# A change to a kernel

A Trainium2 kernel in raw Bass. Each change is traced through the code before it is run; then its result is given, and at the end why.

## The inputs

From the reference program:

~~~python
kernel_name = 'mk_prb_d2_jaxref_r8_2739e7'
~~~

The reference program's inputs, by name, type and shape:

~~~text
L0_attn_hidden_states: float32 [4, 512, 256]
L0_attn_w_qkv: float32 [768, 256]
L0_attn_b_qkv: float32 [768]
L0_attn_w_out: float32 [256, 256]
L0_attn_b_out: float32 [256]
L0_ffn_gate_weight: float32 [16, 256]
L0_ffn_w_gate: float32 [16, 256, 176]
L0_ffn_w_up: float32 [16, 256, 176]
L0_ffn_w_down: float32 [16, 176, 256]
L0_ffn_ws_gate: float32 [256, 352]
L0_ffn_ws_up: float32 [256, 352]
L0_ffn_ws_down: float32 [352, 256]
L1_attn_w_qkv: float32 [384, 256]
L1_attn_b_qkv: float32 [384]
L1_attn_w_out: float32 [256, 256]
L1_attn_b_out: float32 [256]
L1_ffn_W1: float32 [7, 256, 256]
L1_ffn_Wg: float32 [7, 256, 256]
L1_ffn_W2: float32 [7, 256, 256]
L1_ffn_Ws1: float32 [256, 256]
L1_ffn_Wsg: float32 [256, 256]
L1_ffn_Ws2: float32 [256, 256]
L1_ffn_gate_w: float32 [256, 7]
L1_ffn_gate_b: float32 [7]
L1_ffn_biases: float32 [7]
~~~

## The kernel

This version passes the check below. Parts that the changes do not touch are left out, as marked.

~~~python
import concourse.bass as bass
from concourse import mybir
from contextlib import ExitStack
P = 128
B, S, H = 4, 512, 256
T = B * S
TT = T // P
KH = H // P
QT = S // P
E0, TOP0, F0, FS0 = 16, 4, 176, 352
E1, TOP1, F1 = 7, 3, 256
NE, TOP, F = (E0, E1), (TOP0, TOP1), (F0, F1)
NPAIR = tuple(-(-(T * k // P + e - 1) // 2) for e, k in zip(NE, TOP))
PAD = 4 * P
ROWS = tuple(-(-2 * n * P // PAD) * PAD for n in NPAIR)
HX = H + 2
WD = 2 * KH * P + H
# ... lines 18 to 20 left out
WE1 = KH * 2 * WD
NCH1 = (E1 + 1) * KH
# ... lines 23 to 26 left out
AW1 = KH * (H + 2 * NG * HD) + KH * H + KH * (E1 + 1)
NJ = T // P
CF0 = P + 1 + E0 * E0 + E1 * E1 + R
# ... lines 30 to 32 left out
BF = 6 + 3 + 2 * E1 + 2 * H
def program(nc, x_in, aw0_in, aw1_in, ws0_in, moe0_in, moe1_in, pad_in, const_in, bias_in, out):
# ... lines 35 to 37 left out
    with ctx:
# ... lines 39 to 43 left out
        SM, M = 4096, 6688
# ... lines 45 to 70 left out
        def areas(l, cols):
            e, k = NE[l], TOP[l]
            shapes = {"r8": [TT, 8], "m8": [TT, 8], "i8": [TT, 8], "fi": [TT, k], "oh": [TT, k, e], "mask": [TT, e],
                      "tmp": [TT, k, e], "scan0": [25, e], "scan1": [25, e], "base": [TT, e], "cmpb": [2 * NPAIR[l] * e]}
# ... lines 75 to 81 left out
        wexp = [place("wexp0", M, [P, E0 * WE0], f32r), place("wexp1", M, [P, E1 * WE1], f32r)]
        ws_raw = place("ws_raw", M, [P, NFS0, WD])
        w_shared = [[place(f"wsh0_{f}", work0 + 2 * WD * f, [P, 2, WD], f32r) for f in range(NFS0)],
                    [place(f"wsh1_{f}", c, [P, 2, WD], f32r) for f, c in enumerate((xt1 + 8192, on1 + 4104))]]
        stage0 = place("stage0", stg0, [P, 3, WR0])
        stage1 = place("stage1", M + 34912, [P, 4, WD])
# ... lines 88 to 110 left out
        before, ones = const[:, CF0:CF0 + P], const[:, CF0 + P:CF0 + 2 * P]
# ... lines 112 to 118 left out
        gate_b, route_b = bias[:, 9:9 + E1], bias[:, 9 + E1:9 + 2 * E1]
        bo = [bias[:, BF - (2 - i) * H:BF - (1 - i) * H] for i in range(2)]
# ... lines 121 to 142 left out
        (w1_hi, w1_lo), _ = attention_weights(1, AW1, H + 2 * NG * HD, E1 + 1)
# ... lines 144 to 170 left out
        s_dve, s_xb, s_ve, s_rt = sem("s_dve"), sem("s_xb"), sem("s_ve"), sem("s_rt")
        s_xn, s_xnT, s_xh, s_xl = sem("s_xn"), sem("s_xnT"), sem("s_xh"), sem("s_xl")
# ... lines 173 to 176 left out
        a_cx, a_ch, a_cl, a_o, a_y = (sem(n) for n in ("a_cx", "a_ch", "a_cl", "a_o", "a_y"))
        f_gu, f_s, f_h, f_hi, f_lo, f_dn, f_y = (sem(n) for n in ("f_gu", "f_s", "f_h", "f_hi", "f_lo", "f_dn", "f_y"))
# ... lines 179 to 183 left out
        m_raw, m_whi, m_wlo, m_ps = [sem(f"m_raw{i}") for i in range(4)], sem("m_whi"), sem("m_wlo"), sem("m_ps")
# ... lines 185 to 189 left out
        def pairs(l, n):
            return n + l * NPAIR[0]
        def pairs_by_two(l, step, n):
            return step * (n + l * (NPAIR[0] // 2))
# ... lines 194 to 202 left out
            return 2 * (n + l * TOP0)
        def sums(l, b):
            return b if l == 0 else B - 1 + b
        b_pj, b_kv, b_hi, b_lo, b_vt, b_va = (sem(n) for n in ("b_pj", "b_kv", "b_hi", "b_lo", "b_vt", "b_va"))
        b_qd, b_kd, b_sn, b_mx = (sem(n) for n in ("b_qd", "b_kd", "b_sn", "b_mx"))
        b_m1, b_m2, b_mt, b_qm, b_st, b_ex = (sem(n) for n in ("b_m1", "b_m2", "b_mt", "b_qm", "b_st", "b_ex"))
        b_km = sem("b_km")
        b_pv, b_ot, b_ox, b_rc, b_on, b_nt = (sem(n) for n in ("b_pv", "b_ot", "b_ox", "b_rc", "b_on", "b_nt"))
        b_nh, b_nl, b_o, b_y = (sem(n) for n in ("b_nh", "b_nl", "b_o", "b_y"))
        xg = [nc.dram_tensor(f"xg{l}", (ROWS[l], HX), f32, kind="Internal").ap() for l in range(2)]
        yk = [nc.dram_tensor(f"yk{l}", (TOP[l] * T + PAD, H), f32, kind="Internal").ap() for l in range(2)]
        block = ctx.enter_context(nc.Block())
        SPLIT_A0, SPLIT_A1 = 1, 3
        BY_DVE = (5, 6, 7, 8, 10, 12, 14, 15)
        def low_ready(engine, e):
            if e in BY_DVE:
# ... lines 219 to 224 stand in the diff
            return ((0, 2), (3, 0), (6, 7), (4, 5))[b][k] if layer == 1 else 2 * b + k
        def routes(b, s):
            return isinstance(b, int) and b == 0 and s == NG
        def turns(s, following):
            never = QT * R
            if s == NG + 1:
                return {"maxima": 1, "project": never, "values": 4, "outputs": 14}
            if following and NG - 3 <= s < NG:
                return {"maxima": 1, "project": 13, "values": never, "outputs": 11}
            return {"maxima": 1, "project": never, "values": never, "outputs": 14}
        @block.sync
        def _(sp):
            for b in range(B):
                sp.dma_start(x[:, b * QT:(b + 1) * QT, :],
                             x_in[b * S:(b + 1) * S, :].rearrange("(p t) h -> p t h", t=QT)).then_inc(s_x[b], 16)
            sp.dma_start(const[:], const_in).then_inc(s_c, 16)
# ... lines 241 to 244 left out
            for l in range(2):
                n = ROWS[l] // PAD
                sp.dma_start(xg[l].rearrange("(n p) h -> n p h", p=PAD),
                             pad_in[l * PAD:(l + 1) * PAD, :].unsqueeze(0).broadcast_to([n, PAD, HX])).then_inc(m_init, 16)
# ... lines 249 to 269 left out
            for j in range(2, NPAIR[0]):
                load_pair(0, j)
                for e in more.get(j, ()):
# ... lines 273 to 279 left out
            for i in range(2):
                sp.wait_ge(m_st[i], pairs_by_two(0, 32, NPAIR[0] // 2))
# ... lines 282 to 304 left out
                    sp.wait_ge(b_qm, u - 1)
                else:
                    sp.wait_ge(b_km, u + 1)
                sp.dma_start(qs[u % 2][0:24 * R, :].bitcast(f32),
                             qc[g % 4 * 32:g % 4 * 32 + 32, g // 4].bitcast(f32)).then_inc(b_qd, 16)
            for u in range(B * NG):
                stack_keys(u)
                stack_queries(u)
            def load_weights(n):
                if n >= 4:
                    sp.wait_ge(m_wlo, n - 3)
                sp.dma_start(stage1[:, n % 4, :], moe1_in[n * P:(n + 1) * P, :]).then_inc(m_raw[n % 4], 16)
            for n in range(4):
                load_weights(n)
            sp.wait_ge(m_scat, scattered(1, 16 * TT * TOP1))
# ... lines 320 to 330 stand in the diff
                sp.wait_ge(m_st[i], pairs_by_two(1, 32, len(range(i, NPAIR[1], 2))))
            for b in range(B):
                for k in range(TOP1):
                    load_results(1, b, k)
            for b in range(B):
                sp.wait_ge(f_y, batches(1, b + 1))
                sp.wait_ge(m_fin, b + 1)
                sp.dma_start(out[b * S:(b + 1) * S, :].rearrange("(p t) h -> p t h", t=QT),
                             x[:, b * QT:(b + 1) * QT, :]).then_inc(s_out, 16)
            sp.wait_ge(s_out, 16 * B)
        @block.gpsimd
        def _(pool):
            nc.gpsimd.memset(zero[:, 0:1], 0.0).then_inc(s_zero, 1)
            nc.gpsimd.memset(zero[:, 1:2], -0.5).then_inc(s_zero, 1)
            pool.wait_ge(s_zero, 2)
            def high(o, i):
                return nc.gpsimd.tensor_tensor(o, i, zero[:, 0:1].broadcast_to([P, i.shape[1]]), ALU.add)
            def root(layer, b):
                pool.wait_ge(s_ve, layer * B + b + 1)
                nc.gpsimd.tensor_tensor(rs[:, 2, b * QT:(b + 1) * QT], rs[:, 0, b * QT:(b + 1) * QT],
# ... lines 351 to 360 stand in the diff
                    pool.wait_ge(m_slot, layers(l, 1))
                    pool.wait_ge(m_init, 2 * 16)
                    pool.wait_ge(s_xn, (l + 1) * TT)
                if t == 0:
                    if k:
                        pool.wait_ge(m_scat, scattered(l, 16 * TT * k))
                    def column(n):
                        return xn[l][:, :, H + n:H + n + 1].rearrange("p t o -> p (t o)")
                    nc.gpsimd.tensor_tensor(column(0), token, choice[:, k:k + 1].broadcast_to([P, TT]), ALU.add).then_inc(m_dc, 1)
                    high(column(1), wk[l][:].rearrange("p (t k) -> p t k", k=TOP[l])[:, :, k]).then_inc(m_dc, 1)
                    pool.wait_ge(m_dc, choices(l, k + 1))
                at = t * TOP[l] + k
                nc.gpsimd.indirect_dma_start(xg[l], bass.IndirectOffsetOnAxis(ap=slot[l][:, at:at + 1], axis=0),
                                             xn[l][:, t, :], None).then_inc(m_scat, 16)
            def results(l, j):
                pool.wait_ge(m_ix, pairs(l, j + 1))
                pool.wait_ge(m_y, pairs(l, j + 1))
                for i in range(2):
                    nc.gpsimd.indirect_dma_start(yk[l], bass.IndirectOffsetOnAxis(ap=dest[:, j % 8, i:i + 1], axis=0),
                                                 yb[l][:, j % 2, i, :], None).then_inc(m_st[j % 2], 16)
            def low_expert(e):
                w, r = expert0(e), stage0[:, e % 3, :]
                pool.wait_ge(w_hi, e + 1)
                down = slice(WR0 - H, WR0)
                nc.gpsimd.tensor_tensor(w[:, down], r[:, down], w[:, down].bitcast(f32), ALU.subtract)
                nc.gpsimd.tensor_tensor(w[:, WR0:WE0], r[:, 0:WE0 - WR0], w[:, 0:WE0 - WR0].bitcast(f32),
                                        ALU.subtract).then_inc(w_pool, 1)
            def add_results(b):
                pool.wait_ge(m_yg[b], 16 * (TOP0 + TOP1))
                nc.gpsimd.tensor_tensor(yg[1][b][:, 1], yg[1][b][:, 1], yg[1][b][:, 2], ALU.add).then_inc(m_ps, 1)
            for f in range(NFS0):
                pool.wait_ge(m_wsh, f + 1)
# ... lines 393 to 399 stand in the diff
                    low_expert(early[n])
                dispatch(0, n)
            low_expert(9)
            low_expert(11)
            more = {0: (13,)}
            for j in range(NPAIR[0]):
# ... lines 406 to 440 stand in the diff
        def _(pe):
            def mm3(o, w_hi, w_lo, x_hi, x_lo, first, last):
                nc.tensor.matmul(o, w_hi, x_hi, start=first, stop=False)
                nc.tensor.matmul(o, w_hi, x_lo, start=False, stop=False)
                return nc.tensor.matmul(o, w_lo, x_hi, start=False, stop=last)
            def tokens_t(layer, b):
                pe.wait_ge(s_xn, layer * TT + (b + 1) * QT)
                for k in range(KH):
                    for t in range(QT):
                        ins = nc.tensor.transpose(psum[:, xt_bank(layer, b, k), t * P:(t + 1) * P],
                                                  xn[layer][:, b * QT + t, k * P:(k + 1) * P], ident)
                    ins.then_inc(s_xnT, 1)
            def logits(layer, b, o):
                gate_hi, gate_lo = (w0_hi[2], w0_lo[2]) if layer == 0 else (w1_hi[2], w1_lo[2])
                tok = slice(b * S, (b + 1) * S)
                for k in range(KH):
                    ins = mm3(o, gate_hi[k], gate_lo[k], xt_hi[layer][:, k, tok], xt_lo[layer][:, k, tok], k == 0, k == KH - 1)
                ins.then_inc(s_lg, 1)
            def logits_by_token(layer):
                pe.wait_ge(s_lt, (layer + 1) * B)
                for b in range(B):
                    for t in range(QT):
                        ins = nc.tensor.transpose(psum[:, 4 + b, t * P:(t + 1) * P], lt[layer][:, b, t * P:(t + 1) * P],
                                                  ident)
                ins.then_inc(s_lx, 1)
            def to_tokens(bank, y_hi, y_lo, w_hi, w_lo, first, last):
                for t in range(QT):
                    tok = slice(t * P, (t + 1) * P)
                    ins = mm3(psum[:, bank + t // 2, (t % 2) * H:(t % 2 + 1) * H], y_hi[:, tok], y_lo[:, tok],
                              w_hi, w_lo, first and t % 2 == 0, last and t % 2 == 1)
# ... lines 471 to 476 left out
            def shared_up(l, j, nf):
# ... lines 478 to 481 left out
                for c in range(2):
                    for i in range(KH):
                        col = slice((c * KH + i) * P, (c * KH + i + 1) * P)
                        ins = mm3(psum[:, 2 * c + j % 2, :], w_shared[l][f][:, 0, col], w_shared[l][f][:, 1, col],
                                  xt_hi[l][:, i, tok], xt_lo[l][:, i, tok], i == 0, i == KH - 1)
                ins.then_inc(f_gu, 1)
            def shared_down(l, j, nf):
# ... lines 489 to 492 left out
                to_tokens(6, hs_hi[l][:, j % 4, :], hs_lo[l][:, j % 4, :], w_shared[l][f][:, 0, WC:WD], w_shared[l][f][:, 1, WC:WD],
# ... lines 494 to 503 left out
            def pair_up(l, j, off):
# ... lines 505 to 508 left out
                for i in range(2):
                    o = psum[:, 2 * (j % 2) + i, 0:width]
                    for c in range(KH):
                        at = (c * width, WR0 + c * width) if l == 0 else (2 * c * WD, (2 * c + 1) * WD)
                        hi, lo = (wexp[l][:, bass.ds(off[i] + a, width)] for a in at)
# ... lines 514 to 526 left out
            def pair_down(l, j, off):
# ... lines 528 to 530 left out
                for i in range(2):
                    o = psum[:, 6, i * H:(i + 1) * H]
                    hi, lo = ([q[l][:, j % 2, i * KH + c, :] for c in range(KH)] for q in (hbh, hbl))
                    if l == 0:
                        w = [wexp[0][:, bass.ds(off[i] + a, H)] for a in (WR0 - 2 * H, WE0 - H, WR0 - H)]
# ... lines 536 to 540 left out
                    else:
                        for c in range(KH):
                            w = [wexp[1][:, bass.ds(off[i] + ((2 * c + q) * WD + 2 * F1), H)] for q in range(2)]
# ... lines 544 to 547 left out
            def experts_ready(l, j):
                for e in (2 * j, 2 * j + 1):
                    if e < NE[l]:
                        if l == 0:
                            low_ready(pe, e)
                        else:
                            pe.wait_ge(m_wlo, KH * (e + 1))
            def routed(l, banks_free):
                offs = {}
                for j in range(NPAIR[l] + 2):
                    if j == 0:
                        banks_free(4)
                        pair_t(l, 0)
                    if j + 1 < NPAIR[l]:
                        pair_t(l, j + 1)
                    if j < NPAIR[l]:
                        offs[j] = [pe.value_load(eid[0:1, 2 * j + i:2 * j + i + 1], min_val=0,
                                                 max_val=(NE[l] - 1) * (WE0, WE1)[l]) for i in range(2)]
                        experts_ready(l, j)
                        if j < 2:
                            banks_free(2 * j)
                        pair_up(l, j, offs[j])
                    if 0 <= j - 1 < NPAIR[l]:
                        hidden_t(l, j - 1)
                    if j >= 2:
                        if j == 2:
                            banks_free(6)
                        pair_down(l, j - 2, offs[j - 2])
# ... lines 576 to 591 left out
            def attention0(b, last):
                pe.wait_ge(a_lo, b * 4 + 4)
                for t in range(QT):
                    if t == 2:
                        pe.wait_ge(a_y, b + 1)
# ... lines 597 to 602 left out
                if not last:
                    project0(0, 4, b + 1, 4)
                for t in range(QT):
                    pe.wait_ge(a_p, b * QT + (t + 1))
                    if not last:
# ... lines 608 to 611 left out
                if not last:
# ... lines 613 to 619 left out
                if not last:
# ... lines 621 to 653 left out
            def after_attention0(bank):
                if bank == 2:
                    pe.wait_ge(a_y, B + 1)
            routed(0, after_attention0)
            pe.wait_ge(m_y, pairs(0, NPAIR[0]))
# ... lines 659 to 705 left out
            def stage(b, s, last, early={}):
                front, back = not (last and s == NG), s >= 1
                following = not last and s >= 1
                turn = turns(s, following)
                for i in range(QT * R):
# ... lines 711 to 718 left out
                    if i == turn["maxima"] and back:
                        if s == 2:
                            pe.wait_ge(b_on, b * NG + 1)
                        if not last and s in (NG - 2, NG - 1, NG):
# ... lines 723 to 751 left out
            def sequence(b, last):
                for s in range(2, NG + (1 if last else 2)):
                    stage(b, s, last)
                if last:
# ... lines 756 to 806 left out
            def after_outputs(bank):
                pe.wait_ge(b_y, bank // 2 + 1)
            routed(1, after_outputs)
            pe.wait_ge(m_wlo, NCH1)
            pe.wait_ge(m_h, pairs(1, NPAIR[1]))
            shared_up(1, 0, NFS1)
            shared_up(1, 1, NFS1)
            pe.wait_ge(m_y, pairs(1, NPAIR[1]))
# ... lines 815 to 819 left out
        def _(act):
            def copy(o, i):
                return nc.scalar.copy(o, i)
            def high_parts(layer, b):
                for k in range(KH):
                    act.wait_ge(s_xnT, layer * 2 * B + b * KH + k + 1)
                    copy(xt_hi[layer][:, k, b * S:(b + 1) * S], psum[:, xt_bank(layer, b, k), :]).then_inc(s_xh, 1)
            def normalised(layer, b):
                act.wait_ge(s_nm, layer * B + b + 1)
                for t in range(b * QT, (b + 1) * QT):
                    nc.scalar.activation(xn[layer][:, t, 0:H], x[:, t, :], ACT.Identity, scale=rs[:, 4, t:t + 1],
                                         bias=rs[:, 7, t:t + 1]).then_inc(s_xn, 1)
            def logits(layer, b, o):
                act.wait_ge(s_lg, layer * B + b + 1)
                copy(lt[layer][:, b, :], o).then_inc(s_lt, 1)
# ... lines 835 to 843 left out
            def high_expert(e):
                w, r = expert0(e), stage0[:, e % 3, :]
                act.wait_ge(w_raw[e % 3], 16 * (e // 3 + 1))
                copy(w[:, 0:WR0 - H], r[:, 0:WR0 - H])
                nc.scalar.activation(w[:, WR0 - H:WR0], r[:, WR0 - H:WR0], ACT.Identity, scale=upper).then_inc(w_hi, 1)
# ... lines 849 to 873 left out
            def routed(l, weights):
                pair_high(l, 0)
                for j in range(NPAIR[l] + 2):
                    if j + 1 < NPAIR[l]:
                        pair_high(l, j + 1)
                    if j < NPAIR[l]:
                        pair_silu(l, j)
                    if 0 <= j - 1 < NPAIR[l]:
                        hidden_high(l, j - 1)
                    if j >= 2:
                        pair_out(l, j - 2)
                    weights(j)
# ... lines 886 to 904 left out
            def attention0(b, last):
# ... lines 906 to 909 left out
                if not last:
                    projections(b + 1, 4)
                else:
                    high_expert(7)
# ... lines 914 to 916 left out
                if not last:
# ... lines 918 to 921 left out
                if not last:
# ... lines 923 to 925 left out
            for f in range(NFS0):
                copy(w_shared[0][f][:, 0, :], ws_raw[:, f, :]).then_inc(m_wsh, 1)
            for b in range(B):
                logits(0, b, psum[:, 2 * b, :])
            gating_exp(E0, 1, TT)
            shared(0, NFS0)
            act.wait_ge(s_c, 32)
            projections(0, 0)
            values_projected(0, 4)
            values_by_key0(0)
            act.wait_ge(m_wsl, NFS0)
            high_expert(0)
            for b in range(B - 1):
                attention0(b, False)
                if b < 2:
                    high_expert(2 * b + 1)
                    high_expert(2 * b + 2)
            act.wait_ge(a_pj, 6 * B)
            high_expert(5)
# ... lines 945 to 957 stand in the diff
            routed(0, more_experts)
            act.wait_ge(s_split, SPLIT_A1)
            for i in range(2):
                act.wait_ge(m_st[i], pairs_by_two(0, 32, NPAIR[0] // 2))
            for b in range(B):
                for k in (2, 3):
                    r = k * T + b * S
                    act.dma_start(yg[0][b][:, k], yk[0][r:r + S, :].rearrange("(p t) h -> p t h", t=QT)).then_inc(m_yg[b], 16)
            for n in range(2):
                copy(qs[n], zero[:, 0:1].broadcast_to([P, S])).then_inc(b_km, 1)
            for n in range(4):
                copy(km[n], max_rows.unsqueeze(2).broadcast_to([P, R, S])).then_inc(b_km, 1)
            def compact(n, b1, o, at):
                act.wait_ge(b_pj, b1 * 3 + (at + 1))
                if not (isinstance(b1, int) and b1 == 0):
# ... lines 973 to 990 left out
            def stage(b, s, last):
                back, following = s >= 1, not last and s >= 1
                if s >= 2:
                    outputs(b, s - 2)
                for t in range(QT):
                    if isinstance(b, int) and (b, s, t) == (0, 2, 1):
                        gating_exp(E1, 2, TT)
# ... lines 998 to 1007 left out
                if last and s == NG:
# ... lines 1009 to 1025 left out
            for b in range(1, B - 1):
                for s in range(2, NG + 2):
                    stage(b, s, False)
            for s in range(2, NG + 1):
                stage(B - 1, s, True)
            def weights_high(n):
                act.wait_ge(m_raw[n % 4], 16 * (n // 4 + 1))
                if n >= 10:
                    act.wait_ge(b_o, B)
                if n < E1 * KH:
                    o = wexp[1][:, n * 2 * WD:n * 2 * WD + WD]
                else:
                    o = w_shared[1][n - E1 * KH][:, 0, :]
                copy(o, stage1[:, n % 4, :]).then_inc(m_whi, 1)
            act.wait_ge(m_scat, scattered(1, 16 * TT * TOP1))
            for n in range(2 * B):
# ... lines 1042 to 1051 stand in the diff
            shared(1, NFS1)
        @block.vector
        def _(dve):
            v = nc.vector
            done = [0]
            def then(ins):
                done[0] += 1
                ins.then_inc(s_dve, 1)
                dve.wait_ge(s_dve, done[0])
            def moments(layer, b):
                for t in range(b * QT, (b + 1) * QT):
                    ins = v.bn_stats(st[:, t, :], x[:, t, :])
                then(ins)
                for t in range(b * QT, (b + 1) * QT):
                    ins = v.bn_aggr(mv[:, t, :], st[:, t, :])
                then(ins)
                tiles = slice(b * QT, (b + 1) * QT)
                v.tensor_scalar(rs[:, 0, tiles], mv[:, tiles, 1], EPS, None, ALU.add).then_inc(s_ve, 1)
            def root(layer, b):
                tiles = slice(b * QT, (b + 1) * QT)
                ve, r0, t1, rstd = (rs[:, i, tiles] for i in (0, 2, 3, 4))
                dve.wait_ge(s_rt, layer * B + b + 1)
                then(v.tensor_tensor(t1, r0, r0, ALU.mult))
                then(v.tensor_tensor(t1, t1, ve, ALU.mult))
                then(v.tensor_scalar(t1, t1, -0.5, 1.5, ALU.mult, ALU.add))
# ... lines 1077 to 1079 left out
            def low_parts(layer, b):
                for k in range(KH):
                    dve.wait_ge(s_xh, layer * 2 * B + b * KH + k + 1)
                    tok = slice(b * S, (b + 1) * S)
                    v.tensor_tensor(xt_lo[layer][:, k, tok], psum[:, xt_bank(layer, b, k), :], xt_hi[layer][:, k, tok].bitcast(f32),
                                    ALU.subtract).then_inc(s_xl, 1)
            def take_logits(layer, ne):
                dve.wait_ge(s_lx, layer + 1)
                logits = psum[:, 4:8, :].rearrange("p b (t e) -> p (b t) e", e=P)[:, :, 0:ne]
                if layer == 0:
                    v.tensor_copy(lg[:, :, 0:ne], logits).then_inc(s_lc, 1)
                else:
                    v.tensor_tensor(lg[:, :, 0:ne], logits, gate_b.unsqueeze(1).broadcast_to([P, TT, ne]),
                                    ALU.add).then_inc(s_lc, 1)
                dve.wait_ge(s_lc, layer + 1)
            def add_to_tokens(tiles, bank):
                return v.tensor_tensor(x[:, tiles, :], x[:, tiles, :],
                                       psum[:, bank:bank + 2, :].rearrange("p c (t h) -> p (c t) h", h=H), ALU.add)
# ... lines 1098 to 1103 left out
            def exponents(l):
                e = NE[l]
                then(v.reduce_max(mx1, lg[:, :, 0:e], AX.X))
                v.tensor_tensor(pr[:, :, 0:e], lg[:, :, 0:e], mx1.unsqueeze(2).broadcast_to([P, TT, e]),
                                ALU.subtract).then_inc(s_ex, 1)
            def mask_steps(l):
# ... lines 1110 to 1121 left out
                note(v.tensor_tensor(p, p, mx1.unsqueeze(2).broadcast_to([P, TT, e]), ALU.mult))
                yield
                noted()
                if l == 1:
                    note(v.tensor_tensor(r8[:, :, 0:e], p, route_b.unsqueeze(1).broadcast_to([P, TT, e]), ALU.add))
# ... lines 1127 to 1139 left out
                note(v.tensor_tensor(oh[:].rearrange("p t k e -> p (t k) e"),
                                     fi[:].rearrange("p t k -> p (t k)").unsqueeze(2).broadcast_to([P, TT * k, e]),
                                     numbers[:, 0:e].unsqueeze(1).broadcast_to([P, TT * k, e]), ALU.is_equal))
# ... lines 1143 to 1155 left out
            def slot_steps(l):
                e, k, q, nb = NE[l], TOP[l], rt[l], 2 * NPAIR[l]
# ... lines 1158 to 1162 left out
                for n, d in enumerate((1, 2, 4, 8)):
                    a, c = scan[n % 2], scan[(n + 1) % 2]
                    note(v.tensor_tensor(c[:, 8:25, :], a[:, 8:25, :], a[:, 8 - d:25 - d, :], ALU.add))
# ... lines 1166 to 1168 left out
                note(v.tensor_tensor(cb, cnt.unsqueeze(2).broadcast_to([P, e, NJ]),
                                     fills.unsqueeze(1).broadcast_to([P, e, NJ]), ALU.is_gt))
# ... lines 1171 to 1176 left out
                note(v.tensor_tensor(ce, low[l].rearrange("p (a b) -> p a b", b=e),
                                     nblk.unsqueeze(1).broadcast_to([P, e, e]), ALU.mult))
# ... lines 1179 to 1183 left out
                note(v.tensor_tensor(base[:], base[:], scan[0][:, 8:24, :], ALU.add))
                yield
                noted()
                note(v.scalar_tensor_tensor(out=base[:], in0=first_block.unsqueeze(1).broadcast_to([P, TT, e]),
                                            scalar=float(P), in1=base[:], op0=ALU.mult, op1=ALU.add))
                yield
                noted()
                note(v.tensor_tensor(tmp[:], oh[:], base[:].unsqueeze(2).broadcast_to([P, TT, k, e]), ALU.mult))
# ... lines 1192 to 1198 left out
                note(v.tensor_tensor(tmp[:], oh[:], p.unsqueeze(2).broadcast_to([P, TT, k, e]), ALU.mult))
# ... lines 1200 to 1205 left out
                if l == 1:
# ... lines 1207 to 1212 left out
                    note(v.tensor_tensor(weight, weight, sm1.unsqueeze(2).broadcast_to([P, TT, k]), ALU.mult))
# ... lines 1214 to 1216 left out
                note(v.tensor_tensor(at, blocks[0:1, 0:nb].unsqueeze(2).broadcast_to([1, nb, e]),
                                     first_block[0:1].unsqueeze(1).broadcast_to([1, nb, e]), ALU.is_ge))
# ... lines 1219 to 1223 left out
                v.tensor_scalar(eid[0:1, 0:nb], small[0:1, 0:nb], -1.0, float((WE0, WE1)[l]),
                                ALU.add, ALU.mult).then_inc(m_slot, 1)
                dve.wait_ge(m_slot, layers(l, 1))
                yield
            def shared(l, nf, between):
# ... lines 1229 to 1232 left out
                for j in range(B * nf):
# ... lines 1234 to 1239 left out
                    v.tensor_tensor(hs_lo[l][:, j % 4, :], hhs[l][:, j % 2, :], hs_hi[l][:, j % 4, :].bitcast(f32),
                                    ALU.subtract).then_inc(f_lo, 1)
# ... lines 1242 to 1249 left out
            def pair_low(l, j):
                dve.wait_ge(m_xh, pairs(l, j + 1))
                v.tensor_tensor(xbl[l][:, j % 2].rearrange("p c t -> p (c t)"), psum[:, 4, :],
                                xbh[l][:, j % 2].rearrange("p c t -> p (c t)").bitcast(f32), ALU.subtract).then_inc(m_xl, 1)
# ... lines 1254 to 1260 left out
                v.tensor_tensor(hb[l][:, :, 0:F[l]], sgb[l][:, :, 0:F[l]], g[:, :, F[l]:2 * F[l]], ALU.mult).then_inc(m_h, 1)
            def hidden_low(l, j):
                dve.wait_ge(m_hh, pairs(l, j + 1))
                v.tensor_tensor(hbl[l][:, j % 2].rearrange("p c t -> p (c t)"), psum[:, 5, :],
                                hbh[l][:, j % 2].rearrange("p c t -> p (c t)").bitcast(f32), ALU.subtract).then_inc(m_hl, 1)
            def routed(l, weights):
                pair_index(l, 0)
                pair_low(l, 0)
                for j in range(NPAIR[l] + 1):
                    if j + 1 < NPAIR[l]:
                        pair_index(l, j + 1)
                        pair_low(l, j + 1)
                    if j < NPAIR[l]:
                        pair_hidden(l, j)
                    if j >= 1:
                        hidden_low(l, j - 1)
# ... lines 1277 to 1282 stand in the diff
                    noted()
                    note(v.tensor_tensor(x[:, tiles, :], x[:, tiles, :], yg[0][b][:, k], ALU.add))
                if b:
                    dve.wait_ge(m_ps, sums(0, b))
                    noted()
                    note(add_to_tokens(tiles, bank))
# ... lines 1289 to 1294 stand in the diff
                    note(v.tensor_tensor(x[:, b * QT:(b + 1) * QT, :], x[:, b * QT:(b + 1) * QT, :], yg[1][b][:, k], ALU.add))
                    if k == 0:
                        yield
                noted()
            def projections(b1, o0):
                for n in range(4):
                    dve.wait_ge(a_hi, b1 * 4 + (n + 1))
                    v.scalar_tensor_tensor(out=qk_lo[:, n, :], in0=psum[:, o0 + n, :], scalar=bq0[:, n:n + 1],
                                           in1=qk_hi[:, n, :].bitcast(f32), op0=ALU.add, op1=ALU.subtract).then_inc(a_lo, 1)
            for b in range(B):
                dve.wait_ge(s_x[b], 16)
                moments(0, b)
                if b >= 1:
                    root(0, b - 1)
            low_parts(0, 0)
            root(0, B - 1)
            low_parts(0, 1)
            dve.wait_ge(s_wh, 1)
            v.tensor_tensor(awr[0][:, AW0:2 * AW0], raw0[:], awr[0][:, 0:AW0].bitcast(f32),
                            ALU.subtract).then_inc(s_split, 1)
            low_parts(0, 2)
            low_parts(0, B - 1)
            take_logits(0, E0)
            exponents(0)
            to_mask, to_slots = mask_steps(0), slot_steps(0)
            def routing0(j, half):
                if j < 6:
                    for _ in range(4):
                        next(to_mask, None)
                if j == 7 and half == 0:
                    place_totals(0, 4)
# ... lines 1326 to 1332 stand in the diff
            dve.wait_ge(f_y, batches(0, B))
            dve.wait_ge(s_c, 32)
            projections(0, 0)
            def values_by_key0(b1):
                for c in range(2):
                    dve.wait_ge(a_vh, b1 * 2 + (c + 1))
                    v.tensor_tensor(v_lo[:, 2 * c:2 * c + 2, :], psum[:, 6 + c, :].rearrange("p (t h) -> p t h", h=H),
                                    v_hi[:, 2 * c:2 * c + 2, :].bitcast(f32), ALU.subtract).then_inc(a_vl, 1)
            def attention0(b, last):
                for t in range(QT):
                    dve.wait_ge(a_sc, b * QT + (t + 1))
                    v.reduce_max(sm[:, 0, t:t + 1], psum[:, t, :], AX.X).then_inc(a_m, 1)
                    dve.wait_ge(a_m, b * QT + (t + 1))
                    v.tensor_scalar(sm[:, 1, t:t + 1], sm[:, 0, t:t + 1], -1.0 / 16.0, None, ALU.mult).then_inc(a_n, 1)
                for t in range(QT):
                    dve.wait_ge(a_e, b * QT + (t + 1))
# ... lines 1349 to 1356 stand in the diff
                    dve.wait_ge(a_ph, b * QT + (t + 1))
                    q = slice(t * P, (t + 1) * P)
# ... lines 1359 to 1364 stand in the diff
                    dve.wait_ge(a_ch, b * 2 + (c + 1))
                    v.tensor_tensor(c_lo[:, c, :], psum[:, c, :], c_hi[:, c, :].bitcast(f32), ALU.subtract).then_inc(a_cl, 1)
                if not last:
                    values_by_key0(b + 1)
                dve.wait_ge(a_o, b + 1)
                add_to_tokens(bass.ts(b, QT), 2).then_inc(a_y, 1)
            v.memset(sm[:, 3, 0:1], 0.0).then_inc(a_y, 1)
            values_by_key0(0)
            def low_expert(e):
                w, r = expert0(e), stage0[:, e % 3, :]
                dve.wait_ge(w_hi, e + 1)
                down = slice(WR0 - H, WR0)
                v.tensor_tensor(w[:, down], r[:, down], w[:, down].bitcast(f32), ALU.subtract)
                v.tensor_tensor(w[:, WR0:WE0], r[:, 0:WE0 - WR0], w[:, 0:WE0 - WR0].bitcast(f32),
                                ALU.subtract).then_inc(w_dve, 1)
# ... lines 1380 to 1391 stand in the diff
            combine0(0, 0)
            moments(1, 0)
            root(1, 0)
            combine0(1, 4)
            low_parts(1, 0)
            moments(1, 1)
            root(1, 1)
            def clear():
                then(v.memset(va[:], 0.0))
                v.memset(va[:, :, :, HD:HD + 1], 1.0)
                then(v.memset(mz[:].bitcast(mybir.dt.uint32), 0))
            NP = NG * QT * R
            def compact(n, b1, o, at):
                dve.wait_ge(b_hi, b1 * 3 + (at + 1))
                if n < 2:
                    v.scalar_tensor_tensor(out=qc[:, n, 2, :], in0=o, scalar=bq1[:, n:n + 1],
                                           in1=qc[:, n, 0, :].bitcast(f32), op0=ALU.add, op1=ALU.subtract).then_inc(b_lo, 1)
                else:
                    v.tensor_tensor(kc[:, 1, :], kv[:], kc[:, 0, :].bitcast(f32), ALU.subtract).then_inc(b_lo, 1)
# ... lines 1411 to 1414 left out
            def normalise(b, g):
                dve.wait_ge(b_ox, b * NG + (g + 1))
                o = psum[:, 0, :].rearrange("p (q c) -> p q c", c=32)
                v.reciprocal(rec[:].unsqueeze(2), o[:, :, HD:HD + 1]).then_inc(b_rc, 1)
                dve.wait_ge(b_rc, b * NG + (g + 1))
                v.tensor_tensor(on[:, bass.ts(b, QT), g * 32:(g + 1) * 32].rearrange("p t (r d) -> p t r d", d=HD),
                                o[:, :, 0:HD].rearrange("p (t r) d -> p t r d", r=R),
                                rec[:].rearrange("p (t r) -> p t r", r=R).unsqueeze(3).broadcast_to([P, QT, R, HD]),
                                ALU.mult).then_inc(b_on, 1)
            def stage(b, s, last, early={}):
                front, following = not (last and s == NG), not last and s >= 1
                turn = turns(s, following)
                first = isinstance(b, int) and b == 0
                for i in range(QT * R):
# ... lines 1429 to 1436 left out
                    if i == turn["maxima"] + 1 and s >= 1:
                        dve.wait_ge(b_mt, b * NG + s)
                        v.tensor_tensor(qm[(s - 1) % 2], psum[:, 0, :], qs[(s - 1) % 2].bitcast(f32),
                                        ALU.add).then_inc(b_qm, 1)
# ... lines 1441 to 1447 left out
                if front:
# ... lines 1449 to 1455 left out
                    v.scalar_tensor_tensor(out=z[:, :, :, 1], in0=m, scalar=-1.0, in1=z[:, :, :, 0].bitcast(f32),
                                           op0=ALU.mult, op1=ALU.subtract).then_inc(b_m2, 1)
# ... lines 1458 to 1469 left out
            take_logits(1, E1)
            exponents(1)
            for s in range(1, NG + 2):
                stage(0, s, False)
            for _ in to_slots1:
                pass
                pass
            for b in range(1, B - 1):
                for s in range(2, NG + 2):
                    stage(b, s, False)
            for s in range(2, NG + 1):
                stage(B - 1, s, True)
            normalise(B - 1, NG - 1)
            dve.wait_ge(m_scat, scattered(1, 16 * TT * TOP1))
            for n in range(2 * B):
                dve.wait_ge(b_nh, n + 1)
# ... lines 1486 to 1497 stand in the diff
                        yield
                    v.memset(rs[:, 7, b:b + 1], 0.0).then_inc(m_fin, 1)
                    yield
            to_tokens = all_results()
            def add_results(j, half):
                if j >= 3 and j % 2:
                    next(to_tokens, None)
            shared(1, NFS1, add_results)
            for _ in to_tokens:
                pass
def kernel(**inputs):
    import numpy as np
    import concourse.bacc as bacc
    from concourse.bass_utils import run_bass_kernel_spmd
    a = {k: np.ascontiguousarray(v) for k, v in inputs.items()}
# ... lines 1513 to 1540 left out
    experts1 = np.concatenate([a["L1_ffn_W1"], a["L1_ffn_Wg"], a["L1_ffn_W2"]], 2).reshape(E1 * KH * P, WD)
# ... lines 1542 to 1558 left out
    for e in range(E1):
        const[:, P + 1 + E0 * E0 + e * E1:P + 1 + E0 * E0 + e * E1 + e] = 1.0
    bias = np.concatenate([columns(a["L0_attn_b_qkv"]), columns(a["L1_attn_b_qkv"]),
                           np.broadcast_to(a["L1_ffn_gate_b"], (P, E1)),
                           np.broadcast_to(a["L1_ffn_biases"], (P, E1)),
                           np.broadcast_to(a["L0_attn_b_out"], (P, H)),
                           np.broadcast_to(a["L1_attn_b_out"], (P, H))], 1)
# ... lines 1566 to 1575 left out
    return r.results[0]["out_0"].reshape(B, S, H)
~~~

## The check

Each version is built for the chip and then run in the instruction-level simulator with its race detector on. The run must end, and the outputs must be finite and agree with the reference within bounds. A version can fail by a data race, a semaphore race, a deadlock, NaN or inf, wrong values, a read of memory that it has not written, or a refusal by the build. The simulator fills memory that was never written with NaN and refuses most reads of bytes that still belong to an earlier tile. The race detector takes semaphore waits and drains, with what follows from them, as order. Queue order serves between TensorE's matmuls and transposes, except in the row-tile case below; on another engine it does not order a compute instruction's write after an earlier compute instruction's read, whatever the distance. It also counts as data races, when nothing orders them, two engines on one PSUM bank and 32-partition quadrant, reads included; two matmuls from different row tiles of one tiling mode into one bank and quadrant; and two Pool instructions in which different Q7 cores both read or both write the same 16 partitions, the cores being counted from each operand's start partition. A wait on an engine's compute instruction covers its earlier compute instructions. Most reads of SBUF or PSUM bytes last written under another tensor's name are refused, padding included.

## Change 1, to the kernel above

~~~diff
--- before.py
+++ after.py
@@ -219,6 +219,11 @@
                 engine.wait_ge(w_dve, BY_DVE.index(e) + 1)
             else:
                 engine.wait_ge(w_pool, sum(n not in BY_DVE for n in range(e + 1)))
+        def chunk(n):
+            if n < E1 * KH:
+                w = wexp[1][:, n * 2 * WD:(n + 1) * 2 * WD]
+                return w[:, 0:WD], w[:, WD:2 * WD]
+            return w_shared[1][n - E1 * KH][:, 0, :], w_shared[1][n - E1 * KH][:, 1, :]
         def expert0(e):
             return wexp[0][:, e * WE0:(e + 1) * WE0]
         def xt_bank(layer, b, k):
@@ -320,11 +325,11 @@
             sp.wait_ge(b_nt, 2 * B)
             load_pair(1, 0)
             load_pair(1, 1)
-            for n in range(4, 10):
+            for n in range(4, 12):
                 load_weights(n)
             for j in range(2, NPAIR[1]):
                 load_pair(1, j)
-                for n in (2 * j + 6, 2 * j + 7):
+                for n in (2 * j + 8, 2 * j + 9):
                     if n < NCH1:
                         load_weights(n)
             for i in range(2):
@@ -351,10 +356,8 @@
                                         zero[:, 1:2].broadcast_to([P, QT]), ALU.pow).then_inc(s_rt, 1)
             for b in range(B):
                 root(0, b)
-            def add_bias(layer):
-                pool.wait_ge(s_xn, (layer + 1) * TT)
-                nc.gpsimd.tensor_tensor(x[:], x[:], bo[layer].unsqueeze(1).broadcast_to([P, TT, H]),
-                                        ALU.add).then_inc(s_xb, 1)
+            def add_bias(layer, t):
+                nc.gpsimd.tensor_tensor(x[:, t, :], x[:, t, :], bo[layer], ALU.add).then_inc(s_xb, 1)
             def dispatch(l, n):
                 k, t = n // TT, n % TT
                 if n == 0:
@@ -393,7 +396,6 @@
                 nc.gpsimd.tensor_tensor(w_shared[0][f][:, 1, :], ws_raw[:, f, :], w_shared[0][f][:, 0, :].bitcast(f32),
                                         ALU.subtract).then_inc(m_wsl, 1)
             pool.wait_ge(s_c, 32)
-            add_bias(0)
             early = {0: 0, 20: 1, 24: 2, 44: 3, 48: 4}
             for n in range(TT * TOP0):
                 if n in early:
@@ -406,35 +408,30 @@
                 results(0, j)
                 for e in more.get(j, ()):
                     low_expert(e)
-                if j == 16:
+                if j == 2:
+                    pool.wait_ge(a_y, B + 1)
+                if 2 <= j < 2 + TT:
+                    add_bias(0, j - 2)
+                if j == 18:
                     for i, c in enumerate((slice(0, AWA), slice(AWA, AW1))):
                         pool.wait_ge(s_wh, 2 + i)
                         nc.gpsimd.tensor_tensor(awr[1][:, AW1 + c.start:AW1 + c.stop], raw1[i][:],
                                                 awr[1][:, c].bitcast(f32), ALU.subtract).then_inc(s_split, 1)
             for b in range(B):
                 root(1, b)
-            def chunk(n):
-                if n < E1 * KH:
-                    w = wexp[1][:, n * 2 * WD:(n + 1) * 2 * WD]
-                    return w[:, 0:WD], w[:, WD:2 * WD]
-                return w_shared[1][n - E1 * KH][:, 0, :], w_shared[1][n - E1 * KH][:, 1, :]
             for b in range(B):
                 for g in range(NG):
                     pool.wait_ge(b_mt, b * NG + g + 1)
-                    if b == 0 and g == 1:
-                        add_bias(1)
                     u = b * NG + g - 12
                     if 0 <= u < TT:
                         for i in range(TOP1):
                             dispatch(1, u * TOP1 + i)
-            for n in range(NCH1):
-                w_high, w_low = chunk(n)
-                pool.wait_ge(m_whi, n + 1)
-                nc.gpsimd.tensor_tensor(w_low, stage1[:, n % 4, :], w_high.bitcast(f32), ALU.subtract).then_inc(m_wlo, 1)
-                if n >= 12:
-                    results(1, n - 12)
-            for j in range(NCH1 - 12, NPAIR[1]):
+            for j in range(NPAIR[1]):
                 results(1, j)
+                if j == 2:
+                    pool.wait_ge(b_y, B)
+                if 2 <= j < 2 + TT:
+                    add_bias(1, j - 2)
             for b in range(B):
                 add_results(b)
         @block.tensor
@@ -945,13 +942,11 @@
             high_expert(6)
             attention0(B - 1, True)
             act.wait_ge(a_o, B)
-            high_expert(8)
             act.wait_ge(m_scat, scattered(0, 16 * TT * TOP0))
-            high_expert(9)
             def more_experts(j):
-                for e in {0: (10, 11), 1: (12, 13), 2: (14,), 3: (15,)}.get(j, ()):
+                for e in {0: (8, 9), 1: (10, 11), 2: (12, 13), 3: (14,), 4: (15,)}.get(j, ()):
                     high_expert(e)
-                if j == 18:
+                if j == 20:
                     act.wait_ge(s_raw, 3 * 16)
                     for i, c in enumerate((slice(0, AWA), slice(AWA, AW1))):
                         copy(awr[1][:, c], raw1[i][:]).then_inc(s_wh, 1)
@@ -1042,10 +1037,10 @@
                 act.wait_ge(b_nt, n + 1)
                 b, k = n // KH, n % KH
                 copy(on_hi[:, k, b * S:(b + 1) * S], psum[:, n, :]).then_inc(b_nh, 1)
-            for n in range(8):
+            for n in range(10):
                 weights_high(n)
             def more_weights(j):
-                for n in (2 * j + 8, 2 * j + 9):
+                for n in (2 * j + 10, 2 * j + 11):
                     if n < NCH1:
                         weights_high(n)
             routed(1, more_weights)
@@ -1277,6 +1272,7 @@
                     weights(j)
             def combine0(b, bank):
                 dve.wait_ge(f_y, batches(0, b + 1))
+                dve.wait_ge(s_xb, TT)
                 dve.wait_ge(m_yg[b], 16 * TOP0)
                 tiles = slice(b * QT, (b + 1) * QT)
                 for k in range(1 if b else TOP0):
@@ -1289,6 +1285,7 @@
                 noted()
             def combine1(b):
                 dve.wait_ge(f_y, batches(1, b + 1))
+                dve.wait_ge(s_xb, 2 * TT)
                 dve.wait_ge(m_ps, sums(1, b + 1))
                 for k in range(2):
                     noted()
@@ -1326,7 +1323,6 @@
                 if j >= 7:
                     for _ in range(3):
                         next(to_slots, None)
-            dve.wait_ge(s_xb, 1)
             shared(0, NFS0, routing0)
             for _ in to_slots:
                 pass
@@ -1349,8 +1345,6 @@
                     v.reciprocal(sm[:, 3, t:t + 1], sm[:, 2, t:t + 1]).then_inc(a_r, 1)
                     dve.wait_ge(a_r, b * QT + (t + 1))
                     v.tensor_scalar(prob[:, t, :], prob[:, t, :], sm[:, 3, t:t + 1], None, ALU.mult).then_inc(a_p, 1)
-                if last:
-                    low_expert(5)
                 if not last:
                     projections(b + 1, 4)
                 for t in range(QT):
@@ -1359,6 +1353,7 @@
                     v.tensor_tensor(p_lo[:, :, q], psum[:, 4 + t, :].rearrange("p (c q) -> p c q", q=P),
                                     p_hi[:, :, q].bitcast(f32), ALU.subtract).then_inc(a_pl, 1)
                 if last:
+                    low_expert(5)
                     low_expert(6)
                     low_expert(7)
                 for c in range(KH):
@@ -1380,12 +1375,11 @@
             for b in range(B - 1):
                 attention0(b, False)
             attention0(B - 1, True)
-            low_expert(8)
             dve.wait_ge(m_scat, scattered(0, 16 * TT * TOP0))
             v.memset(hb[0][:], 0.0).then_inc(m_pad, 1)
             dve.wait_ge(m_pad, 1)
             def more_experts(j):
-                for e in {0: (10,), 1: (12,), 2: (14,), 3: (15,)}.get(j, ()):
+                for e in {0: (8,), 1: (10,), 2: (12,), 3: (14,), 4: (15,)}.get(j, ()):
                     low_expert(e)
             routed(0, more_experts)
             dve.wait_ge(a_y, B + 1)
@@ -1486,12 +1480,23 @@
                 b, k = n // KH, n % KH
                 v.tensor_tensor(on_lo[:, k, b * S:(b + 1) * S], psum[:, n, :], on_hi[:, k, b * S:(b + 1) * S].bitcast(f32),
                                 ALU.subtract).then_inc(b_nl, 1)
-            dve.wait_ge(s_xb, 2)
-            for b in range(B):
+            def low_chunk(n):
+                w_high, w_low = chunk(n)
+                dve.wait_ge(m_whi, n + 1)
+                v.tensor_tensor(w_low, stage1[:, n % 4, :], w_high.bitcast(f32), ALU.subtract).then_inc(m_wlo, 1)
+            for b in range(B):
+                low_chunk(2 * b)
+                low_chunk(2 * b + 1)
                 dve.wait_ge(b_o, b + 1)
                 add_to_tokens(slice(b * QT, (b + 1) * QT), 2 * b).then_inc(b_y, 1)
             dve.wait_ge(b_y, B)
-            routed(1, lambda j: None)
+            low_chunk(8)
+            low_chunk(9)
+            def more_weights(j):
+                for n in (2 * j + 10, 2 * j + 11):
+                    if n < NCH1:
+                        low_chunk(n)
+            routed(1, more_weights)
             def all_results():
                 for b in range(B):
                     for _ in combine1(b):
~~~

### Trace

1. The hunks, in order.
- `chunk(n)` moves to shared scope: halves of `wexp[1]` and `w_shared[1]`.
- SP: weight loads 4..11 come before the pair loop, then `2j+8, 2j+9` (`stage1`, `m_raw`, `m_wlo`).
- Pool: `add_bias(layer, t)` works on one tile `x[:, t, :]` with one `s_xb` each and has no `s_xn` wait. The early `add_bias(0)` is removed.
- Pool layer 0: `a_y` wait at j=2, biases at j=2..17, `awr[1]` split at j=18.
- Pool layer 1: low chunks leave Pool; `b_y` wait at j=2, biases at j=2..17.
- ACT: experts 8..15 move into `routed(0)`; `awr[1]` copy at j=20; `weights_high` 0..9 come early, then `2j+10, 2j+11`.
- DVE: `combine0` waits `s_xb` 16 and `combine1` waits 32. The waits `s_xb` 1 and 2 are removed.
- DVE: `low_expert(5)` comes later, and 8..15 shift by one trip. `low_chunk` is new (`m_whi`, `m_wlo`).

2. Constants: TT=16, NPAIR[0]=ceil(79/2)=40, NPAIR[1]=ceil(54/2)=27, NCH1=16, WD=768. `2 <= j < 18` gives t=0..15 in both layers. `s_xb` therefore reaches 16 after layer 0 and 32 after layer 1, all from Pool, matching the two new waits. `x[:, t, :]` and `bo[layer]` are both [128, 256] in SBUF and start at partition 0, which is legal on Pool with the same core per partition.

3. Can the layer-0 experts deadlock?
- ACT trip 0 runs `pair_high` 0 and 1, `pair_silu(0)`, then high 8 and 9. PE's `experts_ready(0, 0)` needs only experts 0 and 1.
- DVE trip 0 does low 8 (`w_hi` 9). Pool's `low_expert(9)` needs `w_hi` 10 and `low_expert(11)` needs 12 (ACT trip 1).
- `results(0, 0)` needs `pair_out(0)` at ACT trip 2, and `low_expert(13)` needs high 13 from the same trip.
- PE first needs experts 8 and 9 at j=4, and 14 and 15 at j=7. High 15 comes at ACT trip 4.
- `w_hi` still rises in order 5,6,7,8..15, and the DVE order matches `BY_DVE`.
- SP's order of expert loads against `load_pair(0, ·)` is in lines left out.

The printed lines form no cycle.

4. The `awr[1]` split: Pool at j=18 has passed `results(0, 18)`, which needs `pair_out(18)`. ACT issues that in trip 20, just before the two copies that raise `s_wh`. ACT reaches trip 20 without Pool passing j=18, so `pool.wait_ge(s_wh, 2 + i)` is met.

5. Is `add_bias(0, t)` ordered against other users of `x`?
- ACT's reads in `normalised` are covered by `pool.wait_ge(s_xn, (l + 1) * TT)` in `dispatch`.
- `a_y` counts one memset plus four `add_to_tokens`. `pool.wait_ge(a_y, B + 1)` thus covers DVE's last attention add and all earlier DVE work, `shared(0, ...)` included.
- The next DVE access is in `combine0`, behind `dve.wait_ge(s_xb, TT)`.

Layer 0 is closed on both sides.

6. Layer-1 weight chain, by hand. Load n waits `m_wlo >= n-3`.
- DVE b=0: low 0, 1, then `b_o` 1. b=1: low 2, 3 (`m_wlo`=4). b=2: low 4 needs high 4, which needs load 4 (`m_wlo` 1). b=3: low 7 needs load 7 (`m_wlo` 4).
- Load 11 needs 8, which b=3 delivers. Low 8 and 9 then give 10.
- SP j=2: loads 12 and 13 need 9 and 10. j=3: loads 14 and 15 need 11 and 12, from DVE trip 0, which needs high 10 and 11 from ACT trip 0.
- PE `experts_ready(1, j)` needs `m_wlo` 4, 8, 12, 14 for j=0..3. Count 12 comes at DVE trip 0 and 14 at trip 1.
- DVE trip 2 waits for ACT trip 2. Its `pair_out(0)` needs only DVE's trip-1 work through PE.

No cycle appears. Reuse of slot `n % 4` is safe: `m_wlo >= n-3` covers DVE's read of chunk n-4, and that read waited on `m_whi` for ACT's read. The low halves are written under the same names as before.

7. `weights_high(8)` and `(9)` now run before `routed(1)`. They write `wexp[1]` columns from 12288 to 13056 and from 13824 to 14592. Through `m_wlo` 5 and 6 they are ordered only after `b_o` 2, because the guard is `if n >= 10`. What else is placed at those columns is in lines left out, so this stays open.

8. Is `add_bias(1, t)` ordered against DVE?

Before it: `pool.wait_ge(b_y, B)` covers the four attention adds and the earlier `combine0` work, and `dispatch(1, 0)` covers `s_xn` 32.

After it: the removed `dve.wait_ge(s_xb, 2)` stood ahead of everything DVE later does to `x`. The new wait sits inside `combine1`, behind `dve.wait_ge(f_y, batches(1, b + 1))`.

The add in `shared` is in lines left out, but printed lines point to it:
- PE's `shared_down` fills banks 6 and 7 by token.
- The output DMA of `x` waits on `f_y`.
- The old `s_xb` 1 wait stood directly before `shared(0, ...)`.

So `shared(1, ...)` adds batch 0 into tiles 0..3 and raises `f_y`, and only then can `combine1(0)` reach `s_xb >= 32`. That add has no `s_xb` wait before it.

9. Does another chain order Pool's writes of tiles 0..3 (j=2..5) before that add?
- The add follows PE's `shared_down`, which follows `pe.wait_ge(m_y, pairs(1, NPAIR[1]))` and ACT's `pair_out(26)`. At best that waited on `m_st` for an earlier `results` DMA.
- Those DMAs are issued on Pool's queue after the bias adds, but `results` waits only on `m_ix` and `m_y`, and Pool never waits on `s_xb`.
- The Trainium skill, "GPSIMD Engine Reference", states that completion gates whatever waits on the instruction's semaphore and does not hold back the next Pool instruction. A DMA's `m_st` count therefore shows the DMA landed, not that the earlier add finished.
- `m_wlo`, which PE also waits on, now comes from DVE, so it no longer covers Pool's layer-1 bias adds.
- Pool's only later compute increment is `m_ps`, which is waited on in `combine1`, again too late.

Pool's read-modify-write of `x[:, 0:4, :]` and DVE's read-modify-write of the same bytes have no semaphore between them.

10. Remaining places. `low_expert(5)` now follows the `p_lo` loop and waits on `w_hi` 6, raised before ACT's last `attention0`. Its slot 2 is next needed by expert 8, now later as well. `low_chunk` touches SBUF only, with inputs at partition 0, and adds no PSUM access. The sum into `x` only changes order, so values stay within bounds.

11. Weighing. The unordered pair of steps 8 and 9 is structural and does not depend on the schedule. It disappears only if a wait on a Pool-issued DMA counts as covering Pool's earlier compute. The possible overlap in step 7 would also show as a race. A deadlock through SP's unseen layer-0 load order would be met earlier but is not shown by printed lines. The forecast is a data race on `x` between `add_bias(1, 0..3)` and the first add in `shared(1, ...)`.

Verdict before the run: it fails with a data race (chance of passing: 27 in 100).

### Result

The version failed with a data race.

~~~text
RaceCondition: Single-core race (core 0)
READ(x_49) without proper synchronization with prior op WRITE(x_49) which is Pool instruction #265, but this READ is only synchronized with Pool instructions through #242.
Prior Instruction I-1575 :  PL TensorTensor wait:S[b_y]>=4 out=[dt.float32@x_49_set:[[4096, 128], [1, 256]]] in=[dt.float32@x_49_set:[[4096, 128], [1, 256]], dt.float32@bias_51_set+279:[[535, 128], [1, 256]]] op=AluOpType.add  update:S[s_xb]++1
Current Instruction I-21076 : DVE TensorTensor wait:S[f_dn]>=14 out=[dt.float32@x_49_set:[[4096, 128], [1, 1024]]] in=[dt.float32@x_49_set:[[4096, 128], [1, 1024]], dt.float32@psum_set+3072:[[4096, 128], [1, 1024]]] op=AluOpType.add  update:S[f_y]++1
~~~

## Trying a fix

Steps 8 and 9 found it: Pool's I-1575 is an `add_bias(1, t)` behind `b_y` 4, and DVE's I-21076 is the `f_y` add in `shared(1, ...)`, synchronized only through Pool #242, not #265. `s_xb` 32 must be awaited before `shared(1, ...)`; layer 0 needs nothing.

~~~diff
--- before.py
+++ after.py
@@ -1508,4 +1508,5 @@
                 if j >= 3 and j % 2:
                     next(to_tokens, None)
+            dve.wait_ge(s_xb, 2 * TT)
             shared(1, NFS1, add_results)
             for _ in to_tokens:
~~~

The wait covers all 32 Pool bias adds before DVE's first shared add. Pool reaches them after `b_y` 4 and `results(1, j)` up to j=17, whose inputs DVE supplies in `routed(1)`, so no cycle is visible. The count stops at 32, and the wait in `combine1` becomes redundant. The reported read comes late, after the weight writes of step 7, so a hidden fault could lie mainly in the final combine or output. Passing is likely. Chance of passing: 90 in 100.

The patched version passed the check.

The run confirms that waiting for `s_xb` 32 before `shared(1, ...)` closes the reported race and brings no deadlock; the patched version was not run on a chip. It is a real cure and keeps the whole change. It gives up a possible overlap: the first add touches only tiles 0..3 but waits for all sixteen layer-1 biases. The wait in `combine1` is now redundant. No other printed place needs mending.

## Why change 1 failed

The deciding rule is the checker's: between two engines, only semaphore waits, drains and what follows from them give order. In the kernel before the change, `dve.wait_ge(s_xb, 2)` stood ahead of all of DVE's later layer-1 adds into `x`.

On a chip, harm needs one of the bias adds at j=2..5 to outlast many later pair trips, which nothing shown settles (not run).

The trace in hindsight. Steps 8 and 9 decided it. Step 1 is inexact: on ACT only experts 8 and 9 move into `routed(0)`, while 10..15 were already there and come one trip later. Step 8 inferred the add, which stands in left-out lines, from printed ones, and step 9 guessed the wait of `pair_out(26)`; the message confirms the add, and that no chain through Pool-issued DMAs covers the bias add. Step 5's "next DVE access" and step 3's SP load order also rested partly on left-out lines. The patched version keeps `weights_high(8)` and `(9)` ahead of `routed(1)` and the same expert order, and it passed. The overlap doubt of step 7 and the deadlock doubt of steps 3 and 11 are therefore settled for the simulator.

To carry over. When writes to a buffer move later on one engine and the consumer's wait moves into a helper, find the first instruction on the consuming engine that touches the same bytes and is not ordered ahead of those writes, and check that the wait precedes it. A wait on a DMA issued later from Pool's queue does not by itself cover an earlier Pool compute instruction; it does where Pool waited for that instruction before it issued the DMA.
